# A change to a kernel

A Trainium2 kernel in Tile for eight cores. Each change is traced through the code before it is run; then its result is given, and at the end why.

## The inputs

From the reference program:

~~~python
kernel_name = 'mk_decoder_postln_d1_seqx_r8_1e65b5'
~~~

The reference program's inputs, by name, type and shape, before any split over the cores:

~~~text
x: bfloat16 [4, 512, 128]
ctx_1024: bfloat16 [4, 77, 128]
L0_attn_Wq: bfloat16 [128, 128]
L0_attn_bq: bfloat16 [128]
L0_attn_Wk: bfloat16 [128, 128]
L0_attn_bk: bfloat16 [128]
L0_attn_Wv: bfloat16 [128, 128]
L0_attn_bv: bfloat16 [128]
L0_attn_Wo: bfloat16 [128, 128]
L0_attn_bo: bfloat16 [128]
L0_attn_beta: bfloat16 [16]
L0_xattn_projection: bfloat16 [32, 128]
L0_ffn_gate_w: bfloat16 [128, 8]
L0_ffn_sh_gate: bfloat16 [128, 256]
L0_ffn_sh_up: bfloat16 [128, 256]
L0_ffn_sh_down: bfloat16 [256, 128]
L0_ffn_rt_gate: bfloat16 [8, 128, 256]
L0_ffn_rt_up: bfloat16 [8, 128, 256]
L0_ffn_rt_down: bfloat16 [8, 256, 128]
~~~

## The kernel

This version passes the check below.

~~~python
import math
from concourse import mybir
BF = mybir.dt.bfloat16
F32 = mybir.dt.float32
U32 = mybir.dt.uint32
AF = mybir.ActivationFunctionType
ALU = mybir.AluOpType
AX = mybir.AxisListType
def input_shard_spec():
    return {"x": (None, ("core_a", "core_b", "hbm"), None)}
def kernel(tc, ins, outs):
    nc = tc.nc
    out = outs[0]
    S, NB, D = 4, 64, 128
    EPS = 1e-5
    L = "L0_attn_"
    G = "L0_ffn_"
    from contextlib import ExitStack
    with ExitStack() as st:
        cst = st.enter_context(tc.sbuf_pool(name="cst", bufs=1))
        wk = st.enter_context(tc.sbuf_pool(name="wk", bufs=1))
        ps = st.enter_context(tc.psum_pool(name="ps", bufs=1))
        def sb(shape, dt, name):
            return cst.tile(shape, dt, name=name)
        xt = [sb([128, D], BF, f"xt{t}") for t in range(2)]
        xv = ins["x"].rearrange("s b d -> (s b) d")
        nc.sync.dma_start(out=xt[0][:], in_=xv[0:128, :])
        wraw = sb([128, 4, D], BF, "wraw")
        nc.scalar.dma_start(out=wraw[:, 0, :], in_=ins[L + "Wq"][:, :])
        nc.sync.dma_start(out=wraw[:, 1, :], in_=ins[L + "Wk"][:, :])
        nc.sync.dma_start(out=xt[1][:], in_=xv[128:256, :])
        nc.sync.dma_start(out=wraw[:, 2, :], in_=ins[L + "Wv"][:, :])
        nc.sync.dma_start(out=wraw[:, 3, :], in_=ins[L + "Wo"][:, :])
        par = sb([128, 5], BF, "par")
        def col(ap):
            return ap.rearrange("(p o) -> p o", o=1)
        beta = ins[L + "beta"]
        nc.gpsimd.dma_start(
            out=par[:, 0:1],
            in_=beta.rearrange("(h o) -> h o", o=1).unsqueeze(1).to_broadcast([16, 8, 1]),
        )
        for i, n in enumerate(("bq", "bk", "bv", "bo")):
            nc.gpsimd.dma_start(out=par[:, i + 1 : i + 2], in_=col(ins[L + n]))
        ctx = sb([77, S, D], BF, "ctx")
        nc.gpsimd.dma_start(out=ctx[:], in_=ins["ctx_1024"].rearrange("s l d -> l s d"))
        praw = sb([32, D], BF, "praw")
        nc.gpsimd.dma_start(out=praw[:], in_=ins["L0_xattn_projection"][:, :])
        gw = sb([128, 8], BF, "gw")
        nc.sync.dma_start(out=gw[:], in_=ins[G + "gate_w"][:, :])
        shg = sb([128, 2, 256], BF, "shg")
        nc.sync.dma_start(out=shg[:, 0, :], in_=ins[G + "sh_gate"][:, :])
        nc.sync.dma_start(out=shg[:, 1, :], in_=ins[G + "sh_up"][:, :])
        wg = sb([128, 8, 256], BF, "wg")
        wu = sb([128, 8, 256], BF, "wu")
        wd = sb([128, 9, 2, D], BF, "wd")
        nc.sync.dma_start(out=wg[:], in_=ins[G + "rt_gate"].rearrange("e h i -> h e i"))
        nc.sync.dma_start(out=wu[:], in_=ins[G + "rt_up"].rearrange("e h i -> h e i"))
        nc.sync.dma_start(
            out=wd[:, 8, :, :], in_=ins[G + "sh_down"].rearrange("(p c) h -> p c h", c=2)
        )
        nc.sync.dma_start(
            out=wd[:, 0:8, :, :],
            in_=ins[G + "rt_down"].rearrange("e (p c) h -> p e c h", c=2),
        )
        nc.scalar.preload_act_table_set("natural_log_exp_and_others")
        ident = sb([128, 128], BF, "ident")
        nc.gpsimd.memset(ident[:], 0.0)
        nc.gpsimd.affine_select(
            out=ident[:], in_=ident[:], pattern=[[-1, 128]], compare_op=ALU.not_equal,
            fill=1.0, base=0, channel_multiplier=1,
        )
        cen = sb([128, 128], BF, "cen")
        nc.vector.tensor_scalar(
            out=cen[:], in0=ident[:], scalar1=-1.0 / 128, scalar2=None, op0=ALU.add
        )
        blk = sb([128, 16, 8], BF, "blk")
        nc.gpsimd.memset(blk[:], 1.0)
        nc.gpsimd.affine_select(
            out=blk[:], in_=blk[:], pattern=[[-8, 16], [0, 8]], compare_op=ALU.is_ge,
            fill=0.0, base=0, channel_multiplier=1,
        )
        nc.gpsimd.affine_select(
            out=blk[:], in_=blk[:], pattern=[[8, 16], [0, 8]], compare_op=ALU.is_ge,
            fill=0.0, base=7, channel_multiplier=-1,
        )
        blkm = blk[:].rearrange("p a b -> p (a b)")
        smask = sb([128, 256], BF, "smask")
        nc.vector.memset(smask[:], -1e30)
        for s in range(S):
            nc.vector.memset(smask[32 * s : 32 * s + 32, 64 * s : 64 * s + 64], 0.0)
        epst = sb([128, 1], F32, "epst")
        nc.vector.memset(epst[:], EPS)
        kscale = 2.0 ** -18 / (1e-6 * math.sqrt(32.0))
        lnk = sb([128, 1], F32, "lnk")
        nc.vector.memset(lnk[:], math.log(kscale))
        ones1 = sb([1, 128], BF, "ones1")
        nc.vector.memset(ones1[:], 1.0)
        epsrow = sb([1, 129], BF, "epsrow")
        nc.vector.memset(epsrow[:, 0:128], 0.0)
        nc.vector.memset(epsrow[:, 128:129], 2.0 ** -18)
        iota8 = sb([128, 8], F32, "iota8")
        nc.gpsimd.iota(
            iota8[:], pattern=[[1, 8]], base=0, channel_multiplier=0,
            allow_small_or_imprecise_dtypes=True,
        )
        rfkp = sb([77, S, 128], BF, "rfkp")
        nc.vector.memset(rfkp[:], 0.0)
        parf = sb([128, 5], F32, "parf")
        nc.scalar.activation(out=parf[:, 0:1], in_=par[:, 0:1], func=AF.Exp, scale=-1.0)
        nc.vector.tensor_scalar(
            out=parf[:, 0:1], in0=parf[:, 0:1], scalar1=1.0 / math.sqrt(8.0), scalar2=None,
            op0=ALU.mult,
        )
        nc.vector.tensor_copy(parf[:, 1:5], par[:, 1:5])
        def psum(shape, dt, name, tag, bufs):
            return ps.tile(shape, dt, name=name, tag=tag, bufs=bufs)
        xT = sb([128, 256], BF, "xT")
        wT = sb([128, 4, 128], BF, "wT")
        px = psum([128, 256], BF, "px", "sm", 3)
        pw = psum([128, 3, 128], BF, "pw", "sm", 3)
        for t in range(2):
            nc.tensor.transpose(px[:, 128 * t : 128 * t + 128], xt[t][:], ident[:])
        nc.vector.tensor_copy(xT[:], px[:])
        for i in range(3):
            nc.tensor.transpose(pw[:, i, :], wraw[:, i, :], ident[:])
        nc.scalar.copy(wT[:, 0:3, :], pw[:])
        pwo = psum([128, 128], F32, "pwo", "sm", 3)
        nc.tensor.matmul(pwo[:], lhsT=wraw[:, 3, :], rhs=cen[:], start=True, stop=True)
        qT = sb([128, 4, NB], BF, "qT")
        kT = sb([128, 4, NB], BF, "kT")
        vT = sb([128, 4, NB], BF, "vT")
        pq = psum([128, 4, NB], F32, "pq", "sm", 3)
        nc.tensor.matmul(pq[:], lhsT=wT[:, 0, :], rhs=xT[:], start=True, stop=True)
        pk = psum([128, 4, NB], F32, "pk", "sm", 3)
        nc.tensor.matmul(pk[:], lhsT=wT[:, 1, :], rhs=xT[:], start=True, stop=True)
        nc.vector.tensor_scalar(
            out=qT[:], in0=pq[:], scalar1=parf[:, 1:2], scalar2=parf[:, 0:1],
            op0=ALU.add, op1=ALU.mult,
        )
        nc.scalar.activation(out=kT[:], in_=pk[:], func=AF.Identity, bias=parf[:, 2:3])
        pv_ = psum([128, 4, NB], F32, "pv", "sm", 3)
        nc.tensor.matmul(pv_[:], lhsT=wT[:, 2, :], rhs=xT[:], start=True, stop=True)
        nc.scalar.activation(out=vT[:], in_=pv_[:], func=AF.Identity, bias=parf[:, 3:4])
        nc.vector.tensor_copy(wT[:, 3, :], pwo[:])
        ctxT = sb([128, S, 77], BF, "ctxT")
        pct = psum([128, S, 78], BF, "pct", "sm", 3)
        for s in range(S):
            nc.tensor.transpose(pct[:, s, 0:77], ctx[:, s, :], ident[0:77, 0:77])
        nc.scalar.copy(ctxT[:], pct[:, :, 0:77])
        ppj = psum([128, 32], BF, "ppj", "sm", 3)
        nc.tensor.transpose(ppj[:], praw[:], ident[0:32, 0:32])
        pjT = sb([128, S, 32], BF, "pjT")
        nc.vector.tensor_copy(pjT[:], ppj[:].unsqueeze(1).to_broadcast([128, S, 32]))
        pj1 = pjT[:, 0, :]
        isd = 1.0 / math.sqrt(128.0)
        psc = psum([77, S, 32], F32, "psc", "sm", 3)
        pcc = psum([77, S, 128], F32, "pcc", "sm", 3)
        for s in range(S):
            nc.tensor.matmul(psc[:, s, :], lhsT=ctxT[:, s, :], rhs=pj1, start=True, stop=True)
        for s in range(S):
            nc.tensor.matmul(pcc[:, s, :], lhsT=ctxT[:, s, :], rhs=cen[:], start=True, stop=True)
        for s in range(S):
            nc.scalar.activation(
                out=rfkp[:, s, 32 * s : 32 * s + 32], in_=psc[:, s, :], func=AF.Exp,
                scale=isd, bias=lnk[0:77, :],
            )
        cc1 = sb([77, S, 129], BF, "cc1")
        nc.vector.memset(cc1[:, :, 128:129], 1.0)
        nc.scalar.copy(cc1[:, :, 0:128], pcc[:])
        pkv = psum([128, 129], F32, "pkv", "sm", 3)
        for s in range(S):
            nc.tensor.matmul(
                pkv[:], lhsT=rfkp[:, s, :], rhs=cc1[:, s, :], start=(s == 0), stop=(s == 3)
            )
        kvc = sb([128, 129], BF, "kvc")
        nc.vector.tensor_copy(kvc[:], pkv[:])
        aT = sb([128, 4, NB], BF, "aT")
        def attn(i):
            n = i + 1
            prod = wk.tile([128, n, NB], BF, name=f"prod{i}")
            nc.vector.tensor_tensor(
                out=prod[:], in0=qT[:, i : i + 1, :].to_broadcast([128, n, NB]),
                in1=kT[:, 0:n, :], op=ALU.mult,
            )
            sc = psum([128, n, NB], F32, f"sc{i}", "sm", 3)
            nc.tensor.matmul(sc[:], lhsT=blkm, rhs=prod[:], start=True, stop=True)
            nm = wk.tile([128, NB], BF, name=f"nm{i}")
            nc.vector.tensor_reduce(
                out=nm[:], in_=sc[:].rearrange("p j b -> p b j"), axis=AX.X, op=ALU.max,
                negate=True,
            )
            nc.tensor.matmul(
                sc[:], lhsT=ident[:], rhs=nm[:].unsqueeze(1).to_broadcast([128, n, NB]),
                start=False, stop=True, skip_group_check=True,
            )
            p = wk.tile([128, n, NB], BF, name=f"p{i}")
            nc.scalar.activation(out=p[:], in_=sc[:], func=AF.Exp)
            pv = wk.tile([128, n, NB], BF, name=f"pvv{i}")
            nc.vector.tensor_tensor(out=pv[:], in0=p[:], in1=vT[:, 0:n, :], op=ALU.mult)
            lo = psum([128, 2, NB], F32, f"lo{i}", "sm", 3)
            for j in range(n):
                nc.tensor.matmul(
                    lo[:, 0, :], lhsT=ident[:], rhs=p[:, j, :], start=(j == 0), stop=(j == n - 1)
                )
            for j in range(n):
                nc.tensor.matmul(
                    lo[:, 1, :], lhsT=ident[:], rhs=pv[:, j, :], start=(j == 0), stop=(j == n - 1)
                )
            r = wk.tile([128, NB], F32, name=f"r{i}")
            nc.vector.reciprocal(r[:], lo[:, 0, :])
            nc.vector.tensor_tensor(out=aT[:, i, :], in0=lo[:, 1, :], in1=r[:], op=ALU.mult)
        def rstd(v, name):
            lv = wk.tile([128, 1], F32, name="lv" + name)
            nc.scalar.activation(out=lv[:], in_=v, func=AF.Ln, bias=epst[:])
            r = wk.tile([128, 1], F32, name="rs" + name)
            nc.scalar.activation(out=r[:], in_=lv[:], func=AF.Exp, scale=-0.5)
            return r
        def front(t):
            c0 = 128 * t
            xp = psum([128, 128], F32, f"xp{t}", "sm", 3)
            nc.tensor.matmul(xp[:], lhsT=xT[:, c0 : c0 + 128], rhs=cen[:], start=True, stop=False)
            nc.tensor.matmul(
                xp[:], lhsT=par[:, 4:5].to_broadcast([128, 128]), rhs=cen[:], start=False, stop=False
            )
            nc.tensor.matmul(
                xp[:], lhsT=aT[:, 2 * t : 2 * t + 2, :].rearrange("p a b -> p (a b)"),
                rhs=wT[:, 3, :], start=False, stop=True,
            )
            junk = wk.tile([128, 128], BF, name=f"junk{t}")
            v1 = wk.tile([128, 1], F32, name=f"v1{t}")
            nc.scalar.activation(
                out=junk[:], in_=xp[:], func=AF.Square, scale=isd, accum_out=v1[:]
            )
            r1 = rstd(v1[:], f"a{t}")
            x1b = wk.tile([128, 128], BF, name=f"x1b{t}")
            nc.vector.tensor_scalar(
                out=x1b[:], in0=xp[:], scalar1=r1[:], scalar2=None, op0=ALU.mult
            )
            x1 = wk.tile([128, 128], F32, name=f"x1{t}")
            nc.vector.tensor_scalar(
                out=x1[:], in0=xp[:], scalar1=r1[:], scalar2=None, op0=ALU.mult
            )
            pt = psum([128, 128], BF, f"pt{t}", "sm", 3)
            nc.tensor.transpose(pt[:], x1b[:], ident[:])
            x1T = wk.tile([128, 128], BF, name=f"x1T{t}")
            nc.vector.tensor_copy(x1T[:], pt[:])
            prf = psum([128, 128], F32, f"prf{t}", "sm", 3)
            nc.tensor.matmul(prf[:], lhsT=ident[:], rhs=smask[:, c0 : c0 + 128], start=True, stop=False)
            nc.tensor.matmul(
                prf[:], lhsT=pjT[:].rearrange("p a b -> p (a b)"), rhs=x1T[:], start=False, stop=True
            )
            rfq = wk.tile([128, 128], BF, name=f"rfq{t}")
            nc.scalar.activation(out=rfq[:], in_=prf[:], func=AF.Exp, scale=isd)
            po = psum([128, 129], F32, f"po{t}", "sm", 3)
            nc.tensor.matmul(po[:], lhsT=ones1[:], rhs=epsrow[:], start=True, stop=False)
            nc.tensor.matmul(po[:], lhsT=rfq[:], rhs=kvc[:], start=False, stop=True)
            rn = wk.tile([128, 1], F32, name=f"rn{t}")
            nc.vector.reciprocal(rn[:], po[:, 128:129])
            xp2 = wk.tile([128, 128], F32, name=f"xp2{t}")
            nc.vector.scalar_tensor_tensor(
                out=xp2[:], in0=po[:, 0:128], scalar=rn[:], in1=x1[:], op0=ALU.mult, op1=ALU.add
            )
            return xp2
        def route(t, xp2):
            hl = wk.tile([128, 2, 128], BF, name=f"hl{t}")
            nc.scalar.copy(hl[:, 0, :], xp2[:])
            nc.vector.tensor_tensor(
                out=hl[:, 1, :], in0=xp2[:], in1=hl[:, 0, :], op=ALU.subtract
            )
            v2 = wk.tile([128, 1], F32, name=f"v2{t}")
            junk = wk.tile([128, 128], BF, name=f"junk2{t}")
            nc.scalar.activation(
                out=junk[:], in_=xp2[:], func=AF.Square, scale=isd, accum_out=v2[:]
            )
            r2 = rstd(v2[:], f"b{t}")
            ph = psum([128, 2, 128], BF, f"ph{t}", "sm", 3)
            for k in range(2):
                nc.tensor.transpose(ph[:, k, :], hl[:, k, :], ident[:])
            hlT = wk.tile([128, 2, 128], BF, name=f"hlT{t}")
            nc.vector.tensor_copy(hlT[:], ph[:])
            plg = psum([128, 8], F32, f"plg{t}", "sm", 3)
            for k in range(2):
                nc.tensor.matmul(plg[:], lhsT=hlT[:, k, :], rhs=gw[:], start=(k == 0), stop=(k == 1))
            mx = wk.tile([128, 8], F32, name=f"mx{t}")
            nc.vector.max(out=mx[:], in_=plg[:])
            ix = wk.tile([128, 8], U32, name=f"ix{t}")
            nc.vector.max_index(out=ix[:], in_max=mx[:], in_values=plg[:])
            ixf = wk.tile([128, 1], F32, name=f"ixf{t}")
            nc.vector.tensor_copy(ixf[:], ix[:, 0:1])
            oh = wk.tile([128, 8], BF, name=f"oh{t}")
            nc.vector.tensor_scalar(
                out=oh[:], in0=iota8[:], scalar1=ixf[:], scalar2=None, op0=ALU.is_equal
            )
            pm = psum([128, 8, 128], F32, f"pm{t}", "big", 1)
            for e in range(8):
                nc.tensor.matmul(
                    pm[:, e, :], lhsT=oh[:, e : e + 1].to_broadcast([128, 128]), rhs=ident[:],
                    start=True, stop=True,
                )
            mb = wk.tile([128, 8, 128], BF, name=f"mb{t}")
            nc.scalar.copy(mb[:, 0:4, :], pm[:, 0:4, :])
            nc.vector.tensor_copy(mb[:, 4:8, :], pm[:, 4:8, :])
            x2b = wk.tile([128, 128], BF, name=f"x2b{t}")
            nc.vector.tensor_scalar(
                out=x2b[:], in0=xp2[:], scalar1=r2[:], scalar2=None, op0=ALU.mult
            )
            zn = wk.tile([128, 1], F32, name=f"zn{t}")
            nc.vector.tensor_scalar(
                out=zn[:], in0=mx[:, 0:1], scalar1=r2[:], scalar2=-1.0, op0=ALU.mult, op1=ALU.mult
            )
            ez = wk.tile([128, 1], F32, name=f"ez{t}")
            nc.scalar.activation(out=ez[:], in_=zn[:], func=AF.Exp)
            den = wk.tile([128, 1], F32, name=f"den{t}")
            nc.vector.tensor_scalar(
                out=den[:], in0=ez[:], scalar1=1.0, scalar2=None, op0=ALU.add
            )
            scr = wk.tile([128, 1], F32, name=f"scr{t}")
            nc.vector.reciprocal(scr[:], den[:])
            xs = wk.tile([128, 128], BF, name=f"xs{t}")
            nc.vector.tensor_scalar(
                out=xs[:], in0=xp2[:], scalar1=r2[:], scalar2=scr[:], op0=ALU.mult, op1=ALU.mult
            )
            px2 = psum([128, 2, 128], BF, f"px2{t}", "sm", 3)
            nc.tensor.transpose(px2[:, 0, :], x2b[:], ident[:])
            nc.tensor.transpose(px2[:, 1, :], xs[:], ident[:])
            x2T = wk.tile([128, 2, 128], BF, name=f"x2T{t}")
            nc.vector.tensor_copy(x2T[:], px2[:])
            xm = wk.tile([128, 8, 128], BF, name=f"xm{t}")
            nc.vector.tensor_tensor(
                out=xm[:], in0=x2T[:, 1:2, :].to_broadcast([128, 8, 128]), in1=mb[:], op=ALU.mult
            )
            return x2T, mb, xm
        def swiglu(t, pgu, nm):
            sg = wk.tile([128, 2, 128], BF, name=f"sg{nm}{t}")
            nc.scalar.activation(out=sg[:], in_=pgu[:, 0, :, :], func=AF.Silu)
            a = wk.tile([128, 2, 128], BF, name=f"a{nm}{t}")
            nc.vector.tensor_tensor(out=a[:], in0=sg[:], in1=pgu[:, 1, :, :], op=ALU.mult)
            return a
        def ffn_up(t, x2T, mb, xm):
            psh = psum([128, 2, 2, 128], F32, f"psh{t}", "gu", 2)
            for k in range(2):
                for c in range(2):
                    nc.tensor.matmul(
                        psh[:, k, c, :], lhsT=shg[:, k, c::2], rhs=x2T[:, 0, :], start=True, stop=True
                    )
            ash = swiglu(t, psh, "s")
            pgu = psum([128, 2, 2, 128], F32, f"pgu{t}", "gu", 2)
            for k, w in enumerate((wg, wu)):
                for c in range(2):
                    for e in range(8):
                        nc.tensor.matmul(
                            pgu[:, k, c, :], lhsT=w[:, e, c::2], rhs=xm[:, e, :],
                            start=(e == 0), stop=(e == 7),
                        )
            art = swiglu(t, pgu, "r")
            am = wk.tile([128, 8, 2, 128], BF, name=f"am{t}")
            for h in range(2):
                nc.vector.tensor_tensor(
                    out=am[:, 4 * h : 4 * h + 4],
                    in0=art[:].unsqueeze(1).to_broadcast([128, 4, 2, 128]),
                    in1=mb[:, 4 * h : 4 * h + 4, :].unsqueeze(2).to_broadcast([128, 4, 2, 128]),
                    op=ALU.mult,
                )
            return ash, am
        mine = sb([128, 2, 128], BF, "mine")
        every = sb([128, 2, 8, 128], BF, "every")
        def ffn_down(t, x2T, ash, am):
            py = psum([128, 128], F32, f"py{t}", "y", 1)
            nc.tensor.matmul(py[:], lhsT=x2T[:, 0, :], rhs=ident[:], start=True, stop=False)
            for c in range(2):
                nc.tensor.matmul(py[:], lhsT=ash[:, c, :], rhs=wd[:, 8, c, :], start=False, stop=False)
            for e in range(8):
                for c in range(2):
                    nc.tensor.matmul(
                        py[:], lhsT=am[:, e, c, :], rhs=wd[:, e, c, :],
                        start=False, stop=(e == 7 and c == 1),
                    )
            bs = wk.tile([128, 6], F32, name=f"bs{t}")
            nc.vector.bn_stats(out=bs[:], in_=py[:])
            mv = wk.tile([128, 2], F32, name=f"mv{t}")
            nc.vector.bn_aggr(out=mv[:], in_=bs[:])
            r3 = rstd(mv[:, 1:2], f"c{t}")
            nc.vector.tensor_scalar(
                out=mine[:, t, :], in0=py[:], scalar1=mv[:, 0:1], scalar2=r3[:],
                op0=ALU.subtract, op1=ALU.mult,
            )
        attn(1)
        attn(2)
        nc.vector.tensor_copy(aT[:, 0, :], vT[:, 0, :])
        xpa = front(0)
        attn(3)
        ra = route(0, xpa)
        xpb = front(1)
        rb = route(1, xpb)
        nc.scalar.preload_act_table_set("silu_and_others")
        ua = ffn_up(0, *ra)
        ub = ffn_up(1, *rb)
        nc.scalar.preload_act_table_set("natural_log_exp_and_others")
        ffn_down(0, ra[0], *ua)
        ffn_down(1, rb[0], *ub)
        with tc.collective(replica_groups=[list(range(8))], shared_outs=[every[:]], sems=2) as cc:
            for t in range(2):
                cc.remote_dma_broadcast_einops(
                    every[:, t, :, :], mine[:, t, :], remote_sem=cc.sems[t], repeat="R p f -> S p R f"
                )
            for t in range(2):
                cc.wait_inc(cc.sems[t], 16, acquire=[every[:, t, :, :]])
        for t in range(2):
            for sl in range(2):
                nc.sync.dma_start(
                    out=out[2 * t + sl, :, :].rearrange("(r b) d -> b r d", r=8),
                    in_=every[64 * sl : 64 * sl + 64, t, :, :],
                )
~~~

## The check

Each version is built for the chip and then run in the instruction-level simulator with its race detector on. The run must end, and the outputs must be finite and agree with the reference within bounds. A version can fail by a data race, a semaphore race, a deadlock, NaN or inf, wrong values, a read of memory that it has not written, or a refusal by the build. The simulator fills memory that was never written with NaN and refuses most reads of bytes that still belong to an earlier tile. Tile gives a tile its slot at its first write; tiles of one tag take their slots in the order in which the code first writes them, while other ready work may be reordered; a deadlock over slots is found when the kernel is built.

## Change 1, to the kernel above

~~~diff
--- before.py
+++ after.py
@@ -20,33 +20,57 @@
         cst = st.enter_context(tc.sbuf_pool(name="cst", bufs=1))
         wk = st.enter_context(tc.sbuf_pool(name="wk", bufs=1))
         ps = st.enter_context(tc.psum_pool(name="ps", bufs=1))
+        ET = mybir.EngineType
+        st.enter_context(
+            tc.manual_schedule(engines={ET.PE, ET.DVE, ET.Activation, ET.Pool, ET.SP})
+        )
         def sb(shape, dt, name):
             return cst.tile(shape, dt, name=name)
-        xt = [sb([128, D], BF, f"xt{t}") for t in range(2)]
-        xv = ins["x"].rearrange("s b d -> (s b) d")
-        nc.sync.dma_start(out=xt[0][:], in_=xv[0:128, :])
+        xt = sb([128, 2, D], BF, "xt")
+        nc.sync.dma_start(
+            out=xt[:], in_=ins["x"].rearrange("s b d -> (s b) d").rearrange("(t p) d -> p t d", p=128)
+        )
         wraw = sb([128, 4, D], BF, "wraw")
         nc.scalar.dma_start(out=wraw[:, 0, :], in_=ins[L + "Wq"][:, :])
         nc.sync.dma_start(out=wraw[:, 1, :], in_=ins[L + "Wk"][:, :])
-        nc.sync.dma_start(out=xt[1][:], in_=xv[128:256, :])
-        nc.sync.dma_start(out=wraw[:, 2, :], in_=ins[L + "Wv"][:, :])
-        nc.sync.dma_start(out=wraw[:, 3, :], in_=ins[L + "Wo"][:, :])
         par = sb([128, 5], BF, "par")
         def col(ap):
             return ap.rearrange("(p o) -> p o", o=1)
+        nc.scalar.dma_start(out=par[:, 1:2], in_=col(ins[L + "bq"]))
+        nc.sync.dma_start(out=par[:, 2:3], in_=col(ins[L + "bk"]))
+        nc.sync.dma_start(out=wraw[:, 2, :], in_=ins[L + "Wv"][:, :])
+        nc.sync.dma_start(out=wraw[:, 3, :], in_=ins[L + "Wo"][:, :])
+        ctx = sb([77, S, 129], BF, "ctx")
+        nc.sync.dma_start(out=ctx[:, :, 0:128], in_=ins["ctx_1024"].rearrange("s l d -> l s d"))
+        nc.scalar.preload_act_table_set("natural_log_exp_and_others")
+        ident = sb([128, 128], BF, "ident")
+        nc.vector.memset(ident[:], 0.0)
+        nc.gpsimd.affine_select(
+            out=ident[:], in_=ident[:], pattern=[[-1, 128]], compare_op=ALU.not_equal,
+            fill=1.0, base=0, channel_multiplier=1,
+        )
         beta = ins[L + "beta"]
         nc.gpsimd.dma_start(
             out=par[:, 0:1],
             in_=beta.rearrange("(h o) -> h o", o=1).unsqueeze(1).to_broadcast([16, 8, 1]),
         )
-        for i, n in enumerate(("bq", "bk", "bv", "bo")):
-            nc.gpsimd.dma_start(out=par[:, i + 1 : i + 2], in_=col(ins[L + n]))
-        ctx = sb([77, S, D], BF, "ctx")
-        nc.gpsimd.dma_start(out=ctx[:], in_=ins["ctx_1024"].rearrange("s l d -> l s d"))
+        blk = sb([128, 16, 8], BF, "blk")
+        nc.vector.memset(blk[:], 1.0)
+        nc.gpsimd.affine_select(
+            out=blk[:], in_=blk[:], pattern=[[-8, 16], [0, 8]], compare_op=ALU.is_ge,
+            fill=0.0, base=0, channel_multiplier=1,
+        )
+        nc.gpsimd.affine_select(
+            out=blk[:], in_=blk[:], pattern=[[8, 16], [0, 8]], compare_op=ALU.is_ge,
+            fill=0.0, base=7, channel_multiplier=-1,
+        )
+        blkm = blk[:].rearrange("p a b -> p (a b)")
+        nc.gpsimd.dma_start(out=par[:, 3:4], in_=col(ins[L + "bv"]))
+        nc.gpsimd.dma_start(out=par[:, 4:5], in_=col(ins[L + "bo"]))
         praw = sb([32, D], BF, "praw")
         nc.gpsimd.dma_start(out=praw[:], in_=ins["L0_xattn_projection"][:, :])
         gw = sb([128, 8], BF, "gw")
-        nc.sync.dma_start(out=gw[:], in_=ins[G + "gate_w"][:, :])
+        nc.gpsimd.dma_start(out=gw[:], in_=ins[G + "gate_w"][:, :])
         shg = sb([128, 2, 256], BF, "shg")
         nc.sync.dma_start(out=shg[:, 0, :], in_=ins[G + "sh_gate"][:, :])
         nc.sync.dma_start(out=shg[:, 1, :], in_=ins[G + "sh_up"][:, :])
@@ -62,28 +86,8 @@
             out=wd[:, 0:8, :, :],
             in_=ins[G + "rt_down"].rearrange("e (p c) h -> p e c h", c=2),
         )
-        nc.scalar.preload_act_table_set("natural_log_exp_and_others")
-        ident = sb([128, 128], BF, "ident")
-        nc.gpsimd.memset(ident[:], 0.0)
-        nc.gpsimd.affine_select(
-            out=ident[:], in_=ident[:], pattern=[[-1, 128]], compare_op=ALU.not_equal,
-            fill=1.0, base=0, channel_multiplier=1,
-        )
-        cen = sb([128, 128], BF, "cen")
-        nc.vector.tensor_scalar(
-            out=cen[:], in0=ident[:], scalar1=-1.0 / 128, scalar2=None, op0=ALU.add
-        )
-        blk = sb([128, 16, 8], BF, "blk")
-        nc.gpsimd.memset(blk[:], 1.0)
-        nc.gpsimd.affine_select(
-            out=blk[:], in_=blk[:], pattern=[[-8, 16], [0, 8]], compare_op=ALU.is_ge,
-            fill=0.0, base=0, channel_multiplier=1,
-        )
-        nc.gpsimd.affine_select(
-            out=blk[:], in_=blk[:], pattern=[[8, 16], [0, 8]], compare_op=ALU.is_ge,
-            fill=0.0, base=7, channel_multiplier=-1,
-        )
-        blkm = blk[:].rearrange("p a b -> p (a b)")
+        iota8 = sb([128, 8], U32, "iota8")
+        nc.gpsimd.iota(iota8[:], pattern=[[1, 8]], base=0, channel_multiplier=0)
         smask = sb([128, 256], BF, "smask")
         nc.vector.memset(smask[:], -1e30)
         for s in range(S):
@@ -98,83 +102,58 @@
         epsrow = sb([1, 129], BF, "epsrow")
         nc.vector.memset(epsrow[:, 0:128], 0.0)
         nc.vector.memset(epsrow[:, 128:129], 2.0 ** -18)
-        iota8 = sb([128, 8], F32, "iota8")
-        nc.gpsimd.iota(
-            iota8[:], pattern=[[1, 8]], base=0, channel_multiplier=0,
-            allow_small_or_imprecise_dtypes=True,
-        )
-        rfkp = sb([77, S, 128], BF, "rfkp")
+        rfkp = sb([77, S, 160], BF, "rfkp")
         nc.vector.memset(rfkp[:], 0.0)
+        nc.vector.memset(ctx[:, :, 128:129], 1.0)
+        cen = sb([128, 128], BF, "cen")
+        nc.vector.tensor_scalar(
+            out=cen[:], in0=ident[:], scalar1=-1.0 / 128, scalar2=None, op0=ALU.add
+        )
+        identf = sb([128, 128], F32, "identf")
+        nc.vector.tensor_copy(identf[:], ident[:])
+        isd = 1.0 / math.sqrt(128.0)
+        def psum(shape, dt, name, tag, bufs):
+            return ps.tile(shape, dt, name=name, tag=tag, bufs=bufs)
+        def sm(shape, dt, name):
+            return psum(shape, dt, name, "sm", 4)
+        def gu(shape, dt, name):
+            return psum(shape, dt, name, "gu", 3)
+        xT = sb([128, 256], BF, "xT")
+        wT = sb([128, 4, 128], BF, "wT")
+        px = sm([128, 256], BF, "px")
+        pw = sm([128, 2, 128], BF, "pw")
+        pw2 = sm([128, 128], BF, "pw2")
+        pwo = sm([128, 128], F32, "pwo")
+        for t in range(2):
+            nc.tensor.transpose(px[:, 128 * t : 128 * t + 128], xt[:, t, :], ident[:])
+        nc.vector.tensor_copy(xT[:], px[:])
+        for i in range(2):
+            nc.tensor.transpose(pw[:, i, :], wraw[:, i, :], ident[:])
+        nc.scalar.copy(wT[:, 0:2, :], pw[:])
         parf = sb([128, 5], F32, "parf")
         nc.scalar.activation(out=parf[:, 0:1], in_=par[:, 0:1], func=AF.Exp, scale=-1.0)
         nc.vector.tensor_scalar(
             out=parf[:, 0:1], in0=parf[:, 0:1], scalar1=1.0 / math.sqrt(8.0), scalar2=None,
             op0=ALU.mult,
         )
-        nc.vector.tensor_copy(parf[:, 1:5], par[:, 1:5])
-        def psum(shape, dt, name, tag, bufs):
-            return ps.tile(shape, dt, name=name, tag=tag, bufs=bufs)
-        xT = sb([128, 256], BF, "xT")
-        wT = sb([128, 4, 128], BF, "wT")
-        px = psum([128, 256], BF, "px", "sm", 3)
-        pw = psum([128, 3, 128], BF, "pw", "sm", 3)
-        for t in range(2):
-            nc.tensor.transpose(px[:, 128 * t : 128 * t + 128], xt[t][:], ident[:])
-        nc.vector.tensor_copy(xT[:], px[:])
-        for i in range(3):
-            nc.tensor.transpose(pw[:, i, :], wraw[:, i, :], ident[:])
-        nc.scalar.copy(wT[:, 0:3, :], pw[:])
-        pwo = psum([128, 128], F32, "pwo", "sm", 3)
-        nc.tensor.matmul(pwo[:], lhsT=wraw[:, 3, :], rhs=cen[:], start=True, stop=True)
+        nc.vector.tensor_copy(parf[:, 1:3], par[:, 1:3])
         qT = sb([128, 4, NB], BF, "qT")
         kT = sb([128, 4, NB], BF, "kT")
         vT = sb([128, 4, NB], BF, "vT")
-        pq = psum([128, 4, NB], F32, "pq", "sm", 3)
-        nc.tensor.matmul(pq[:], lhsT=wT[:, 0, :], rhs=xT[:], start=True, stop=True)
-        pk = psum([128, 4, NB], F32, "pk", "sm", 3)
+        pq = sm([128, 3, NB], F32, "pq")
+        nc.tensor.matmul(pq[:], lhsT=wT[:, 0, :], rhs=xT[:, 64:256], start=True, stop=True)
+        pk = sm([128, 4, NB], F32, "pk")
         nc.tensor.matmul(pk[:], lhsT=wT[:, 1, :], rhs=xT[:], start=True, stop=True)
+        nc.tensor.transpose(pw2[:], wraw[:, 2, :], ident[:])
+        nc.tensor.matmul(pwo[:], lhsT=wraw[:, 3, :], rhs=cen[:], start=True, stop=True)
         nc.vector.tensor_scalar(
-            out=qT[:], in0=pq[:], scalar1=parf[:, 1:2], scalar2=parf[:, 0:1],
+            out=qT[:, 1:4, :], in0=pq[:], scalar1=parf[:, 1:2], scalar2=parf[:, 0:1],
             op0=ALU.add, op1=ALU.mult,
         )
         nc.scalar.activation(out=kT[:], in_=pk[:], func=AF.Identity, bias=parf[:, 2:3])
-        pv_ = psum([128, 4, NB], F32, "pv", "sm", 3)
-        nc.tensor.matmul(pv_[:], lhsT=wT[:, 2, :], rhs=xT[:], start=True, stop=True)
-        nc.scalar.activation(out=vT[:], in_=pv_[:], func=AF.Identity, bias=parf[:, 3:4])
-        nc.vector.tensor_copy(wT[:, 3, :], pwo[:])
-        ctxT = sb([128, S, 77], BF, "ctxT")
-        pct = psum([128, S, 78], BF, "pct", "sm", 3)
-        for s in range(S):
-            nc.tensor.transpose(pct[:, s, 0:77], ctx[:, s, :], ident[0:77, 0:77])
-        nc.scalar.copy(ctxT[:], pct[:, :, 0:77])
-        ppj = psum([128, 32], BF, "ppj", "sm", 3)
-        nc.tensor.transpose(ppj[:], praw[:], ident[0:32, 0:32])
-        pjT = sb([128, S, 32], BF, "pjT")
-        nc.vector.tensor_copy(pjT[:], ppj[:].unsqueeze(1).to_broadcast([128, S, 32]))
-        pj1 = pjT[:, 0, :]
-        isd = 1.0 / math.sqrt(128.0)
-        psc = psum([77, S, 32], F32, "psc", "sm", 3)
-        pcc = psum([77, S, 128], F32, "pcc", "sm", 3)
-        for s in range(S):
-            nc.tensor.matmul(psc[:, s, :], lhsT=ctxT[:, s, :], rhs=pj1, start=True, stop=True)
-        for s in range(S):
-            nc.tensor.matmul(pcc[:, s, :], lhsT=ctxT[:, s, :], rhs=cen[:], start=True, stop=True)
-        for s in range(S):
-            nc.scalar.activation(
-                out=rfkp[:, s, 32 * s : 32 * s + 32], in_=psc[:, s, :], func=AF.Exp,
-                scale=isd, bias=lnk[0:77, :],
-            )
-        cc1 = sb([77, S, 129], BF, "cc1")
-        nc.vector.memset(cc1[:, :, 128:129], 1.0)
-        nc.scalar.copy(cc1[:, :, 0:128], pcc[:])
-        pkv = psum([128, 129], F32, "pkv", "sm", 3)
-        for s in range(S):
-            nc.tensor.matmul(
-                pkv[:], lhsT=rfkp[:, s, :], rhs=cc1[:, s, :], start=(s == 0), stop=(s == 3)
-            )
-        kvc = sb([128, 129], BF, "kvc")
-        nc.vector.tensor_copy(kvc[:], pkv[:])
+        nc.scalar.copy(wT[:, 2, :], pw2[:])
         aT = sb([128, 4, NB], BF, "aT")
+        pv_ = sm([128, 4, NB], F32, "pv")
         def attn(i):
             n = i + 1
             prod = wk.tile([128, n, NB], BF, name=f"prod{i}")
@@ -182,8 +161,9 @@
                 out=prod[:], in0=qT[:, i : i + 1, :].to_broadcast([128, n, NB]),
                 in1=kT[:, 0:n, :], op=ALU.mult,
             )
-            sc = psum([128, n, NB], F32, f"sc{i}", "sm", 3)
+            sc = sm([128, n, NB], F32, f"sc{i}")
             nc.tensor.matmul(sc[:], lhsT=blkm, rhs=prod[:], start=True, stop=True)
+            yield
             nm = wk.tile([128, NB], BF, name=f"nm{i}")
             nc.vector.tensor_reduce(
                 out=nm[:], in_=sc[:].rearrange("p j b -> p b j"), axis=AX.X, op=ALU.max,
@@ -195,29 +175,37 @@
             )
             p = wk.tile([128, n, NB], BF, name=f"p{i}")
             nc.scalar.activation(out=p[:], in_=sc[:], func=AF.Exp)
+            yield
             pv = wk.tile([128, n, NB], BF, name=f"pvv{i}")
             nc.vector.tensor_tensor(out=pv[:], in0=p[:], in1=vT[:, 0:n, :], op=ALU.mult)
-            lo = psum([128, 2, NB], F32, f"lo{i}", "sm", 3)
+            l = gu([128, NB], F32, f"l{i}")
             for j in range(n):
                 nc.tensor.matmul(
-                    lo[:, 0, :], lhsT=ident[:], rhs=p[:, j, :], start=(j == 0), stop=(j == n - 1)
+                    l[:], lhsT=ident[:], rhs=p[:, j, :], start=(j == 0), stop=(j == n - 1)
                 )
+            o = gu([128, NB], F32, f"o{i}")
             for j in range(n):
                 nc.tensor.matmul(
-                    lo[:, 1, :], lhsT=ident[:], rhs=pv[:, j, :], start=(j == 0), stop=(j == n - 1)
+                    o[:], lhsT=ident[:], rhs=pv[:, j, :], start=(j == 0), stop=(j == n - 1)
                 )
+            ll = wk.tile([128, NB], F32, name=f"ll{i}")
+            nc.scalar.activation(out=ll[:], in_=l[:], func=AF.Ln)
             r = wk.tile([128, NB], F32, name=f"r{i}")
-            nc.vector.reciprocal(r[:], lo[:, 0, :])
-            nc.vector.tensor_tensor(out=aT[:, i, :], in0=lo[:, 1, :], in1=r[:], op=ALU.mult)
+            nc.scalar.activation(out=r[:], in_=ll[:], func=AF.Exp, scale=-1.0)
+            yield
+            nc.vector.tensor_tensor(out=aT[:, i, :], in0=o[:], in1=r[:], op=ALU.mult)
+            yield
         def rstd(v, name):
             lv = wk.tile([128, 1], F32, name="lv" + name)
             nc.scalar.activation(out=lv[:], in_=v, func=AF.Ln, bias=epst[:])
             r = wk.tile([128, 1], F32, name="rs" + name)
             nc.scalar.activation(out=r[:], in_=lv[:], func=AF.Exp, scale=-0.5)
             return r
-        def front(t):
+        mine = sb([128, 2, 128], BF, "mine")
+        every = sb([128, 2, 8, 128], BF, "every")
+        def half(t):
             c0 = 128 * t
-            xp = psum([128, 128], F32, f"xp{t}", "sm", 3)
+            xp = psum([128, 128], F32, f"xp{t}", "sm", 4)
             nc.tensor.matmul(xp[:], lhsT=xT[:, c0 : c0 + 128], rhs=cen[:], start=True, stop=False)
             nc.tensor.matmul(
                 xp[:], lhsT=par[:, 4:5].to_broadcast([128, 128]), rhs=cen[:], start=False, stop=False
@@ -232,84 +220,85 @@
                 out=junk[:], in_=xp[:], func=AF.Square, scale=isd, accum_out=v1[:]
             )
             r1 = rstd(v1[:], f"a{t}")
+            yield
             x1b = wk.tile([128, 128], BF, name=f"x1b{t}")
             nc.vector.tensor_scalar(
                 out=x1b[:], in0=xp[:], scalar1=r1[:], scalar2=None, op0=ALU.mult
             )
+            pt = sm([128, 128], BF, f"pt{t}")
+            nc.tensor.transpose(pt[:], x1b[:], ident[:])
             x1 = wk.tile([128, 128], F32, name=f"x1{t}")
             nc.vector.tensor_scalar(
                 out=x1[:], in0=xp[:], scalar1=r1[:], scalar2=None, op0=ALU.mult
             )
-            pt = psum([128, 128], BF, f"pt{t}", "sm", 3)
-            nc.tensor.transpose(pt[:], x1b[:], ident[:])
+            yield
             x1T = wk.tile([128, 128], BF, name=f"x1T{t}")
-            nc.vector.tensor_copy(x1T[:], pt[:])
-            prf = psum([128, 128], F32, f"prf{t}", "sm", 3)
+            nc.scalar.copy(x1T[:], pt[:])
+            prf = sm([128, 128], F32, f"prf{t}")
             nc.tensor.matmul(prf[:], lhsT=ident[:], rhs=smask[:, c0 : c0 + 128], start=True, stop=False)
             nc.tensor.matmul(
                 prf[:], lhsT=pjT[:].rearrange("p a b -> p (a b)"), rhs=x1T[:], start=False, stop=True
             )
+            yield
             rfq = wk.tile([128, 128], BF, name=f"rfq{t}")
             nc.scalar.activation(out=rfq[:], in_=prf[:], func=AF.Exp, scale=isd)
-            po = psum([128, 129], F32, f"po{t}", "sm", 3)
+            po = sm([128, 129], F32, f"po{t}")
             nc.tensor.matmul(po[:], lhsT=ones1[:], rhs=epsrow[:], start=True, stop=False)
             nc.tensor.matmul(po[:], lhsT=rfq[:], rhs=kvc[:], start=False, stop=True)
+            yield
             rn = wk.tile([128, 1], F32, name=f"rn{t}")
             nc.vector.reciprocal(rn[:], po[:, 128:129])
             xp2 = wk.tile([128, 128], F32, name=f"xp2{t}")
             nc.vector.scalar_tensor_tensor(
                 out=xp2[:], in0=po[:, 0:128], scalar=rn[:], in1=x1[:], op0=ALU.mult, op1=ALU.add
             )
-            return xp2
-        def route(t, xp2):
-            hl = wk.tile([128, 2, 128], BF, name=f"hl{t}")
-            nc.scalar.copy(hl[:, 0, :], xp2[:])
+            yield
+            ph = sm([128, 128], F32, f"ph{t}")
+            nc.tensor.transpose(ph[:], xp2[:], identf[:])
+            v2 = wk.tile([128, 1], F32, name=f"v2{t}")
+            junk2 = wk.tile([128, 128], BF, name=f"junk2{t}")
+            nc.scalar.activation(
+                out=junk2[:], in_=xp2[:], func=AF.Square, scale=isd, accum_out=v2[:]
+            )
+            yield
+            hlT = wk.tile([128, 2, 128], BF, name=f"hlT{t}")
+            nc.scalar.copy(hlT[:, 0, :], ph[:])
+            r2 = rstd(v2[:], f"b{t}")
             nc.vector.tensor_tensor(
-                out=hl[:, 1, :], in0=xp2[:], in1=hl[:, 0, :], op=ALU.subtract
-            )
-            v2 = wk.tile([128, 1], F32, name=f"v2{t}")
-            junk = wk.tile([128, 128], BF, name=f"junk2{t}")
-            nc.scalar.activation(
-                out=junk[:], in_=xp2[:], func=AF.Square, scale=isd, accum_out=v2[:]
-            )
-            r2 = rstd(v2[:], f"b{t}")
-            ph = psum([128, 2, 128], BF, f"ph{t}", "sm", 3)
-            for k in range(2):
-                nc.tensor.transpose(ph[:, k, :], hl[:, k, :], ident[:])
-            hlT = wk.tile([128, 2, 128], BF, name=f"hlT{t}")
-            nc.vector.tensor_copy(hlT[:], ph[:])
-            plg = psum([128, 8], F32, f"plg{t}", "sm", 3)
+                out=hlT[:, 1, :], in0=ph[:], in1=hlT[:, 0, :], op=ALU.subtract
+            )
+            plg = sm([128, 8], F32, f"plg{t}")
             for k in range(2):
                 nc.tensor.matmul(plg[:], lhsT=hlT[:, k, :], rhs=gw[:], start=(k == 0), stop=(k == 1))
+            yield
+            x2b = wk.tile([128, 128], BF, name=f"x2b{t}")
+            nc.vector.tensor_scalar(
+                out=x2b[:], in0=xp2[:], scalar1=r2[:], scalar2=None, op0=ALU.mult
+            )
+            px2 = sm([128, 2, 128], BF, f"px2{t}")
+            nc.tensor.transpose(px2[:, 0, :], x2b[:], ident[:])
             mx = wk.tile([128, 8], F32, name=f"mx{t}")
             nc.vector.max(out=mx[:], in_=plg[:])
+            yield
             ix = wk.tile([128, 8], U32, name=f"ix{t}")
             nc.vector.max_index(out=ix[:], in_max=mx[:], in_values=plg[:])
-            ixf = wk.tile([128, 1], F32, name=f"ixf{t}")
-            nc.vector.tensor_copy(ixf[:], ix[:, 0:1])
+            zn = wk.tile([128, 1], F32, name=f"zn{t}")
+            nc.vector.tensor_scalar(
+                out=zn[:], in0=mx[:, 0:1], scalar1=r2[:], scalar2=-1.0, op0=ALU.mult, op1=ALU.mult
+            )
             oh = wk.tile([128, 8], BF, name=f"oh{t}")
             nc.vector.tensor_scalar(
-                out=oh[:], in0=iota8[:], scalar1=ixf[:], scalar2=None, op0=ALU.is_equal
-            )
-            pm = psum([128, 8, 128], F32, f"pm{t}", "big", 1)
+                out=oh[:], in0=iota8[:], scalar1=ix[:, 0:1], scalar2=None, op0=ALU.is_equal
+            )
+            ez = wk.tile([128, 1], F32, name=f"ez{t}")
+            nc.scalar.activation(out=ez[:], in_=zn[:], func=AF.Exp)
+            pm = [gu([128, 4, 128], F32, f"pm{t}{h}") for h in range(2)]
             for e in range(8):
                 nc.tensor.matmul(
-                    pm[:, e, :], lhsT=oh[:, e : e + 1].to_broadcast([128, 128]), rhs=ident[:],
-                    start=True, stop=True,
+                    pm[e // 4][:, e % 4, :], lhsT=oh[:, e : e + 1].to_broadcast([128, 128]),
+                    rhs=ident[:], start=True, stop=True,
                 )
-            mb = wk.tile([128, 8, 128], BF, name=f"mb{t}")
-            nc.scalar.copy(mb[:, 0:4, :], pm[:, 0:4, :])
-            nc.vector.tensor_copy(mb[:, 4:8, :], pm[:, 4:8, :])
-            x2b = wk.tile([128, 128], BF, name=f"x2b{t}")
-            nc.vector.tensor_scalar(
-                out=x2b[:], in0=xp2[:], scalar1=r2[:], scalar2=None, op0=ALU.mult
-            )
-            zn = wk.tile([128, 1], F32, name=f"zn{t}")
-            nc.vector.tensor_scalar(
-                out=zn[:], in0=mx[:, 0:1], scalar1=r2[:], scalar2=-1.0, op0=ALU.mult, op1=ALU.mult
-            )
-            ez = wk.tile([128, 1], F32, name=f"ez{t}")
-            nc.scalar.activation(out=ez[:], in_=zn[:], func=AF.Exp)
+            yield
             den = wk.tile([128, 1], F32, name=f"den{t}")
             nc.vector.tensor_scalar(
                 out=den[:], in0=ez[:], scalar1=1.0, scalar2=None, op0=ALU.add
@@ -320,61 +309,64 @@
             nc.vector.tensor_scalar(
                 out=xs[:], in0=xp2[:], scalar1=r2[:], scalar2=scr[:], op0=ALU.mult, op1=ALU.mult
             )
-            px2 = psum([128, 2, 128], BF, f"px2{t}", "sm", 3)
-            nc.tensor.transpose(px2[:, 0, :], x2b[:], ident[:])
             nc.tensor.transpose(px2[:, 1, :], xs[:], ident[:])
+            yield
             x2T = wk.tile([128, 2, 128], BF, name=f"x2T{t}")
             nc.vector.tensor_copy(x2T[:], px2[:])
+            mb = wk.tile([128, 8, 128], BF, name=f"mb{t}")
             xm = wk.tile([128, 8, 128], BF, name=f"xm{t}")
-            nc.vector.tensor_tensor(
-                out=xm[:], in0=x2T[:, 1:2, :].to_broadcast([128, 8, 128]), in1=mb[:], op=ALU.mult
-            )
-            return x2T, mb, xm
-        def swiglu(t, pgu, nm):
-            sg = wk.tile([128, 2, 128], BF, name=f"sg{nm}{t}")
-            nc.scalar.activation(out=sg[:], in_=pgu[:, 0, :, :], func=AF.Silu)
-            a = wk.tile([128, 2, 128], BF, name=f"a{nm}{t}")
-            nc.vector.tensor_tensor(out=a[:], in0=sg[:], in1=pgu[:, 1, :, :], op=ALU.mult)
-            return a
-        def ffn_up(t, x2T, mb, xm):
-            psh = psum([128, 2, 2, 128], F32, f"psh{t}", "gu", 2)
+            xsb = x2T[:, 1:2, :].to_broadcast([128, 4, 128])
+            nc.scalar.copy(mb[:, 4:8, :], pm[1][:])
+            nc.vector.tensor_tensor(out=xm[:, 0:4, :], in0=xsb, in1=pm[0][:], op=ALU.mult)
+            nc.vector.tensor_tensor(out=xm[:, 4:8, :], in0=xsb, in1=mb[:, 4:8, :], op=ALU.mult)
+            nc.scalar.copy(mb[:, 0:4, :], pm[0][:])
+            yield
+            psh = gu([128, 2, 2, 128], F32, f"psh{t}")
             for k in range(2):
                 for c in range(2):
                     nc.tensor.matmul(
                         psh[:, k, c, :], lhsT=shg[:, k, c::2], rhs=x2T[:, 0, :], start=True, stop=True
                     )
-            ash = swiglu(t, psh, "s")
-            pgu = psum([128, 2, 2, 128], F32, f"pgu{t}", "gu", 2)
-            for k, w in enumerate((wg, wu)):
-                for c in range(2):
+            pgu = []
+            for c in range(2):
+                pg = gu([128, 2, 128], F32, f"pgu{t}{c}")
+                for k, w in enumerate((wg, wu)):
                     for e in range(8):
                         nc.tensor.matmul(
-                            pgu[:, k, c, :], lhsT=w[:, e, c::2], rhs=xm[:, e, :],
+                            pg[:, k, :], lhsT=w[:, e, c::2], rhs=xm[:, e, :],
                             start=(e == 0), stop=(e == 7),
                         )
-            art = swiglu(t, pgu, "r")
-            am = wk.tile([128, 8, 2, 128], BF, name=f"am{t}")
-            for h in range(2):
-                nc.vector.tensor_tensor(
-                    out=am[:, 4 * h : 4 * h + 4],
-                    in0=art[:].unsqueeze(1).to_broadcast([128, 4, 2, 128]),
-                    in1=mb[:, 4 * h : 4 * h + 4, :].unsqueeze(2).to_broadcast([128, 4, 2, 128]),
-                    op=ALU.mult,
-                )
-            return ash, am
-        mine = sb([128, 2, 128], BF, "mine")
-        every = sb([128, 2, 8, 128], BF, "every")
-        def ffn_down(t, x2T, ash, am):
+                pgu.append(pg)
+            yield
+            sgs = wk.tile([128, 2, 128], BF, name=f"sgs{t}")
+            nc.scalar.activation(out=sgs[:], in_=psh[:, 0, :, :], func=AF.Silu)
+            ash = wk.tile([128, 2, 128], BF, name=f"ash{t}")
+            nc.vector.tensor_tensor(out=ash[:], in0=sgs[:], in1=psh[:, 1, :, :], op=ALU.mult)
+            am = []
+            for c in range(2):
+                sg = wk.tile([128, 128], BF, name=f"sg{t}{c}")
+                nc.scalar.activation(out=sg[:], in_=pgu[c][:, 0, :], func=AF.Silu)
+                ar = wk.tile([128, 1, 128], BF, name=f"ar{t}{c}")
+                nc.vector.tensor_tensor(out=ar[:, 0, :], in0=sg[:], in1=pgu[c][:, 1, :], op=ALU.mult)
+                amc = wk.tile([128, 8, 128], BF, name=f"am{t}{c}")
+                for h in range(2):
+                    nc.vector.tensor_tensor(
+                        out=amc[:, 4 * h : 4 * h + 4, :], in0=ar[:].to_broadcast([128, 4, 128]),
+                        in1=mb[:, 4 * h : 4 * h + 4, :], op=ALU.mult,
+                    )
+                am.append(amc)
+            yield
             py = psum([128, 128], F32, f"py{t}", "y", 1)
             nc.tensor.matmul(py[:], lhsT=x2T[:, 0, :], rhs=ident[:], start=True, stop=False)
             for c in range(2):
                 nc.tensor.matmul(py[:], lhsT=ash[:, c, :], rhs=wd[:, 8, c, :], start=False, stop=False)
-            for e in range(8):
-                for c in range(2):
+            for c in range(2):
+                for e in range(8):
                     nc.tensor.matmul(
-                        py[:], lhsT=am[:, e, c, :], rhs=wd[:, e, c, :],
+                        py[:], lhsT=am[c][:, e, :], rhs=wd[:, e, c, :],
                         start=False, stop=(e == 7 and c == 1),
                     )
+            yield
             bs = wk.tile([128, 6], F32, name=f"bs{t}")
             nc.vector.bn_stats(out=bs[:], in_=py[:])
             mv = wk.tile([128, 2], F32, name=f"mv{t}")
@@ -384,20 +376,64 @@
                 out=mine[:, t, :], in0=py[:], scalar1=mv[:, 0:1], scalar2=r3[:],
                 op0=ALU.subtract, op1=ALU.mult,
             )
-        attn(1)
-        attn(2)
+            yield
+        def go(g, n=1):
+            for _ in range(n):
+                next(g)
+        a1, a2, a3 = attn(1), attn(2), attn(3)
+        go(a1), go(a2), go(a3)
+        nc.tensor.matmul(pv_[:], lhsT=wT[:, 2, :], rhs=xT[:], start=True, stop=True)
+        nc.vector.tensor_copy(parf[:, 3:4], par[:, 3:4])
+        go(a1)
+        nc.scalar.activation(out=vT[:], in_=pv_[:], func=AF.Identity, bias=parf[:, 3:4])
+        go(a2), go(a3)
         nc.vector.tensor_copy(aT[:, 0, :], vT[:, 0, :])
-        xpa = front(0)
-        attn(3)
-        ra = route(0, xpa)
-        xpb = front(1)
-        rb = route(1, xpb)
+        nc.vector.tensor_copy(wT[:, 3, :], pwo[:])
+        go(a1), go(a1), go(a2)
+        ctxT = sb([128, S, 77], BF, "ctxT")
+        pct = gu([128, S, 78], BF, "pct")
+        for s in range(S):
+            nc.tensor.transpose(pct[:, s, 0:77], ctx[:, s, 0:128], ident[0:77, 0:77])
+        ppj = gu([128, 32], BF, "ppj")
+        nc.tensor.transpose(ppj[:], praw[:], ident[0:32, 0:32])
+        pjT = sb([128, S, 32], BF, "pjT")
+        go(a3), go(a2), go(a3)
+        A, B = half(0), half(1)
+        go(A)
+        nc.scalar.copy(ctxT[:], pct[:, :, 0:77])
+        nc.vector.tensor_copy(pjT[:], ppj[:].unsqueeze(1).to_broadcast([128, S, 32]))
+        go(B)
+        psc = gu([77, S, 32], F32, "psc")
+        for s in range(S):
+            nc.tensor.matmul(psc[:, s, :], lhsT=ctxT[:, s, :], rhs=pjT[:, 0, :], start=True, stop=True)
+        nc.scalar.activation(
+            out=rfkp[:, :, 0:32], in_=psc[:], func=AF.Exp, scale=isd, bias=lnk[0:77, :]
+        )
+        rfkf = rfkp[:].rearrange("p a b -> p (a b)")
+        go(A)
+        pkv = gu([128, 129], F32, "pkv")
+        for s in range(S):
+            nc.tensor.matmul(
+                pkv[:], lhsT=rfkf[:, 128 * s : 128 * s + 128], rhs=ctx[:, s, :],
+                start=(s == 0), stop=(s == 3),
+            )
+        kvm = wk.tile([128, 1], F32, name="kvm")
+        nc.vector.tensor_reduce(out=kvm[:], in_=pkv[:, 0:128], axis=AX.X, op=ALU.add)
+        nc.vector.tensor_scalar(
+            out=kvm[:], in0=kvm[:], scalar1=1.0 / 128, scalar2=None, op0=ALU.mult
+        )
+        kvc = sb([128, 129], BF, "kvc")
+        nc.vector.tensor_scalar(
+            out=kvc[:, 0:128], in0=pkv[:, 0:128], scalar1=kvm[:], scalar2=None, op0=ALU.subtract
+        )
+        nc.vector.tensor_copy(kvc[:, 128:129], pkv[:, 128:129])
+        for _ in range(10):
+            go(B), go(A)
         nc.scalar.preload_act_table_set("silu_and_others")
-        ua = ffn_up(0, *ra)
-        ub = ffn_up(1, *rb)
+        go(A)
+        go(B), go(B)
         nc.scalar.preload_act_table_set("natural_log_exp_and_others")
-        ffn_down(0, ra[0], *ua)
-        ffn_down(1, rb[0], *ub)
+        go(A), go(B), go(A), go(B)
         with tc.collective(replica_groups=[list(range(8))], shared_outs=[every[:]], sems=2) as cc:
             for t in range(2):
                 cc.remote_dma_broadcast_einops(
~~~

### Trace

1. The diff in its order:
   - `tc.manual_schedule` names PE, DVE, Activation, Pool and SP.
   - `xt` becomes one tile. DMAs are redistributed over the queues. `ctx` grows to 129 columns with a ones column.
   - Constants move; `iota8` becomes U32; `rfkp` becomes [77,4,160]; `identf` is new.
   - Tags: `sm` has 4 buffers, `gu` 3, `y` 1; `big` is gone.
   - Prologue: `pw2` splits off `pw`, `pq` covers three steps, and `pv_` is declared before `attn` but written later.
   - `attn` becomes a generator; `lo` splits into `l` and `o` in `gu`; the reciprocal becomes Ln and Exp.
   - `half` merges the front, route and FFN parts as a generator; `pm` and `pgu` are split in `gu`; `ph` is an fp32 transpose.
   - The driver interleaves `a1,a2,a3,A,B`; `kvc` is centred on DVE.

2. PSUM space. Every tile is at most 2 KiB per partition: `pm` [4,128] F32 is 2048 bytes, `psh` is 2048, `sc3` is 4·64·4 = 1024. The total is 4+3+1 = 8 banks, which the Trainium skill gives as the whole of a partition's PSUM. It fits with nothing spare.

3. `rfkp` shift. Does the flat slice put each block where the old code did? Sample s starts at 160s; the slice starts at 128s, so its block lies at column 32s, for s = 0..3: 0, 32, 64, 96. The last slice ends at 512 ≤ 640. For s = 1 it covers flat 128..255: 128..159 are zeros of row 0's tail, 160..191 is the block, and the rest is zeros. The whole tile is memset before, so no unwritten byte is read.

4. `ctx[:, :, 128:129]` is memset to 1.0 and columns 0:128 come by DMA. The matmul reads all 129, so each has a writer. Centring by `kvm`, the mean over 128 columns, equals multiplication by `cen` up to rounding; column 128 is copied uncentred, as the normaliser needs. Values hold.

5. New operands. `nc.tensor.transpose(ph[:], xp2[:], identf[:])` has fp32 in, identity and output. `oh` compares U32 `iota8` with U32 `ix[:, 0:1]`; the skill page on DVE scalars says a pointer scalar is read at its own dtype and converted, and indices 0..7 are exact. GpSimd touches only SBUF here. `qT[:, 0]` is never written, but `attn` is called for 1, 2, 3 only, so it is never read. `scalar2` pairs share F32.

6. `sm` slots in the prologue. First writes in code order are `px, pw, pq, pk, pw2, pwo, sc1, sc2, sc3, pv_`.
   - `px, pw, pq, pk` take four slots.
   - `pw2` follows `px`, freed by `nc.vector.tensor_copy(xT[:], px[:])`.
   - `pwo` follows `pw`, freed by `nc.scalar.copy(wT[:, 0:2, :], pw[:])`.
   - `sc1` follows `pq`, freed by the `qT` op; `sc2` follows `pk`, freed by the `kT` activation; `sc3` follows `pw2`, freed by `nc.scalar.copy(wT[:, 2, :], pw2[:])`.
   All these readers precede the writes that need them, so the code proceeds to here. Now live: `pwo, sc1, sc2, sc3`.

7. The next PE line is `nc.tensor.matmul(pv_[:], lhsT=wT[:, 2, :], ...)`, a fifth tile on four slots. Which of the four can be freed before it?
   - `sc1`: its last reader is `nc.scalar.activation(out=p[:], in_=sc[:], func=AF.Exp)`, which needs the second PE matmul into `sc`, issued in the second `go(a1)`, after `pv_` on PE.
   - `sc2` and `sc3`: the same, later still.
   - `pwo`: its reader is `nc.vector.tensor_copy(wT[:, 3, :], pwo[:])`. On DVE it stands behind `nc.vector.tensor_copy(aT[:, 0, :], vT[:, 0, :])`. `vT` is the activation of `pv_`.

8. Can another order open this? PE and DVE are both listed in `manual_schedule`, whose evident meaning is that each keeps the code's order. On DVE, `nm1`, `nm2` and `nm3` can run, then `aT[:, 0]` stops for `vT`. On Activation, `p1` stops for PE's second `sc1` matmul. PE stops at `pv_`. The cycle is closed: `pv_` waits for a slot; `pwo`'s release waits, through DVE order, for `vT`; `vT` waits for `pv_`. The `sc` releases wait on PE order behind `pv_`. If slots followed the `tile()` calls instead, `pv_` would hold one before `sc1`, and `pwo, pv_, sc1, sc2` would leave none for `sc3`, whose first write precedes those same releases. The count is five live against four either way.

9. `gu` in `attn`: `l1, o1, l2` fill three, and `o2` needs `l1`, whose reader `ll1` on Activation comes earlier in code. `pct` and `ppj` likewise follow tiles whose readers were issued before. No wait turns back there.

10. `gu` at `pm`. Before the loop A has done 2 stages and B 1; in iteration k, B does stage 1+k and then A does stage 2+k. A writes its two `pm` halves in stage 9 (k=7). B writes its two in stage 9 at k=8, before A's stage 10. The demand is four tiles on three slots: B's first half takes the third slot, and its second waits for A's `pm[0]` or `pm[1]`. These are released in A's stage 11 by the `xm` op and the `mb` copies. The `mb[:, 4:8]` copy from `pm[1]` depends on no transpose, but on Activation it is placed after B's `ez`, and after B's stage 10, which has no Activation line; it needs only A's PE matmuls, already issued.

11. Step 10 therefore does not close as a cycle by itself: `nc.scalar.copy(mb[:, 4:8, :], pm[1][:])` can run while PE waits, since A's stage 11 has it ahead of any blocked Activation line, the preceding one being A's stage 9 `ez` and B's `ez`, both fed by DVE. A scheduler holding strict code order across engines would still stick there, but the printed lines do not settle that.

12. Tail: `rstd` on DVE statistics, the preload pairing, and the `py` tag with one buffer: A's `py` is read by bn_stats and the `mine` op in A's last stage. The order `go(A), go(B), go(A), go(B)` writes B's `py` on PE before A's reads in code, but A's DVE reads stand behind no B `py` reader: DVE has A's stage 15 first. It closes.

13. Weighing: arithmetic and operands hold. The place met first is `pv_`, where five `sm` tiles must live on four banks and every release stands behind `pv_` in an engine's kept order. It does not depend on timing. The forecast is a deadlock over slots, found when the kernel is built.

Verdict before the run: it deadlocks (chance of passing: 7 in 100).

### Result

The version deadlocked.

~~~text
concourse.bass_interp.DeadlockException: Deadlock detected!
Tile pv_197 (needed by I-212, InstMatmult from kernel.py::385) is waiting for a slot of tag 'sm' of pool 'ps' (bufs=4); all of that tag's slots are held by pwo_173, sc1_202, sc2_206, sc3_210.
If the tiles on a line above must be live at the same time, raise bufs= for their tag or give some of them another tag.
Core 0, ins I-216, InstMatmult from kernel.py::172 deadlocked waiting for instruction I-212, InstMatmult from kernel.py::385 to start in instruction I-216
Core 0, ins I-218, InstActivation from kernel.py::177 deadlocked waiting for instruction I-216, InstMatmult from kernel.py::172 to complete in instruction I-218
Core 0, ins I-219, InstActivation from kernel.py::388 deadlocked waiting for instruction I-212, InstMatmult from kernel.py::385 to complete in instruction I-219
Core 0, ins I-219, InstActivation from kernel.py::388 deadlocked waiting for instruction I-218, InstActivation from kernel.py::177 to start in instruction I-219
Core 0, ins I-222, InstMatmult from kernel.py::172 deadlocked waiting for instruction I-216, InstMatmult from kernel.py::172 to start in instruction I-222
Core 0, ins I-224, InstActivation from kernel.py::177 deadlocked waiting for instruction I-222, InstMatmult from kernel.py::172 to complete in instruction I-224
Core 0, ins I-224, InstActivation from kernel.py::177 deadlocked waiting for instruction I-219, InstActivation from kernel.py::388 to start in instruction I-224
Core 0, ins I-227, InstMatmult from kernel.py::172 deadlocked waiting for instruction I-222, InstMatmult from kernel.py::172 to start in instruction I-227
Core 0, ins I-229, InstActivation from kernel.py::177 deadlocked waiting for instruction I-224, InstActivation from /op
~~~

## Trying a fix

Steps 7 and 8 found it: `pv_197`, needed by I-212, waits while `pwo_173`, `sc1_202`, `sc2_206` and `sc3_210` hold the four `sm` slots. A repair must release `pwo` independently of `vT`; moving its DVE copy before the `pv_` matmul does that without another bank.

~~~diff
--- before.py
+++ after.py
@@ -383,4 +383,5 @@
         a1, a2, a3 = attn(1), attn(2), attn(3)
         go(a1), go(a2), go(a3)
+        nc.vector.tensor_copy(wT[:, 3, :], pwo[:])
         nc.tensor.matmul(pv_[:], lhsT=wT[:, 2, :], rhs=xT[:], start=True, stop=True)
         nc.vector.tensor_copy(parf[:, 3:4], par[:, 3:4])
@@ -389,5 +390,4 @@
         go(a2), go(a3)
         nc.vector.tensor_copy(aT[:, 0, :], vT[:, 0, :])
-        nc.vector.tensor_copy(wT[:, 3, :], pwo[:])
         go(a1), go(a1), go(a2)
         ctxT = sb([128, S, 77], BF, "ctxT")
~~~

The copy now follows `prod3` on DVE and needs only the earlier `pwo` matmul, so `pv_` gains a slot. PSUM stays at eight banks. The hidden risks include `l3`, B's second `pm` tile and B's `py`: each waits for a reader later in the code, but on another engine whose queue can reach it. These waits close, so a pass is likely; numerical bounds remain a smaller risk. Chance of passing: 87 in 100.

The patched version passed the check.

The pass confirms that moving one copy frees a slot for `pv_`, and that the later waits named in the forecast close in the build. The patch cures the fault and keeps the bank counts and the interleaving. On DVE the `parf[:, 3:4]` copy and the score maxima now stand behind the `pwo` copy. The "must" in the try is too strong: the message also offers another tag for one of the tiles, which need not release `pwo` earlier. No other place needs mending. The patched version was not run on a chip.

## Why change 1 failed

The deciding rule is that a tile takes its slot at its first write while each engine named in `manual_schedule` keeps the code's order. The first half comes from the check's text; the second from that call and the message's "to start" waits. A holder whose last read stands, on any of those engines, behind the waiting write or its results cannot make room for it.

Before the change the kernel had no `manual_schedule`, and its code wrote `pv_` and copied `pwo` before `attn(1)`, so no kept order on DVE put that copy behind `vT`.

On a chip. The build stops while the instructions are being ordered, so no program exists and nothing reaches a chip.

The trace in hindsight. Steps 7 and 8 decided the case and hold.

Step 9 left out `l3`: with `o2`, `pct` and `ppj` live in `gu`, it waits for the read of `o2` in the later `go(a2)`. DVE can reach that read without `l3`, so no cycle forms. It also left out `o3`, whose slot comes from `l3` once `ll3` has read it; that read stands later in the code, but on Activation, and does not need `o3`. Step 11 left a doubt about a scheduler with strict order across engines; the patched version keeps those `gu` lines and builds, which settles it, as it does the tail of step 12.

To carry over. When a change moves a tile's first write or last read under a manual schedule, list the tag's live tiles at each first write. Where they fill the tag's slots, at least one holder needs last reads that do not stand behind that write, through an engine's kept order or through its results.
